# A change to a kernel

A Trainium2 kernel in raw Bass. Each change is traced through the code before it is run; then its result is given, and at the end why.

## The inputs

From the reference program:

~~~python
kernel_name = 'mk_decoder_postln_d4_seqx_r4_2c54ce'
~~~

The reference program's inputs, by name, type and shape:

~~~text
x: float32 [8, 256, 256]
ctx_1024: float32 [8, 120, 256]
fside_SxS2_0: float32 [256, 120]
mask_BxSxS2_ik1: int32 [8, 256, 120]
mask_BxS2_if0: int32 [8, 120]
L0_attn_Wq: float32 [256, 256]
L0_attn_bq: float32 [256]
L0_attn_Wk: float32 [256, 256]
L0_attn_bk: float32 [256]
L0_attn_Wv: float32 [256, 256]
L0_attn_bv: float32 [256]
L0_attn_Wo: float32 [256, 256]
L0_attn_bo: float32 [256]
L0_xattn_Wq: float32 [256, 256]
L0_xattn_bq: float32 [256]
L0_xattn_Wk: float32 [256, 256]
L0_xattn_bk: float32 [256]
L0_xattn_Wv: float32 [256, 256]
L0_xattn_bv: float32 [256]
L0_ffn_Wg: float32 [256, 8]
L0_ffn_W_in: float32 [8, 256, 1024]
L0_ffn_W_out: float32 [8, 512, 256]
L1_attn_w_lqkv: float32 [128, 384]
L1_attn_b_lqkv: float32 [384]
L1_attn_w_gqkv: float32 [128, 384]
L1_attn_b_gqkv: float32 [384]
L1_attn_w_comp: float32 [1024, 256]
L1_attn_b_comp: float32 [256]
L1_attn_w_lproj: float32 [128, 128]
L1_attn_b_lproj: float32 [128]
L1_attn_w_gproj: float32 [128, 128]
L1_attn_b_gproj: float32 [128]
L1_attn_w_gate: float32 [256, 2]
L1_attn_b_gate: float32 [2]
L1_xattn_WQ: float32 [16, 256, 16]
L1_xattn_WK: float32 [16, 256, 16]
L1_xattn_WV: float32 [16, 256, 16]
L1_xattn_WO: float32 [256, 256]
L1_ffn_weight: float32 [256, 256]
L1_ffn_bias: float32 [256]
L2_attn_proj_w: float32 [256, 768]
L2_attn_proj_b: float32 [768]
L2_attn_filter_time: float32 [2, 1, 512, 256]
L2_xattn_Wq: float32 [256, 256]
L2_xattn_bq: float32 [256]
L2_xattn_Wk: float32 [256, 256]
L2_xattn_bk: float32 [256]
L2_xattn_Wv: float32 [256, 256]
L2_xattn_bv: float32 [256]
L2_xattn_random_weights: float32 [256, 256]
L2_xattn_random_bias: float32 [256]
L2_ffn_router_W: float32 [256, 15]
L2_ffn_router_b: float32 [15]
L2_ffn_sW1: float32 [256, 256]
L2_ffn_sb1: float32 [256]
L2_ffn_sW2: float32 [256, 256]
L2_ffn_sb2: float32 [256]
L2_ffn_eW1: float32 [15, 256, 256]
L2_ffn_eb1: float32 [15, 256]
L2_ffn_eW2: float32 [15, 256, 256]
L2_ffn_eb2: float32 [15, 256]
L3_attn_Wq: float32 [256, 256]
L3_attn_bq: float32 [256]
L3_attn_Wk: float32 [256, 256]
L3_attn_bk: float32 [256]
L3_attn_Wv: float32 [256, 2048]
L3_attn_bv: float32 [2048]
L3_attn_gamma: float32 [256]
L3_attn_beta: float32 [256]
L3_xattn_Wq: float32 [256, 256]
L3_xattn_Wk: float32 [256, 256]
L3_xattn_Wv: float32 [256, 256]
L3_xattn_gq: float32 [16]
L3_xattn_bq: float32 [16]
L3_xattn_gk: float32 [16]
L3_xattn_bk: float32 [16]
L3_xattn_Wp: float32 [256, 256]
L3_xattn_bp: float32 [256]
L3_ffn_wqkv: float32 [2, 256, 1536]
L3_ffn_q_scale: float32 [2, 64]
L3_ffn_k_scale: float32 [2, 64]
L3_ffn_wo: float32 [2, 512, 256]
L3_ffn_ln_g: float32 [2, 256]
L3_ffn_ln_b: float32 [2, 256]
L3_ffn_w1: float32 [2, 256, 1364]
L3_ffn_b1: float32 [2, 1364]
L3_ffn_w2: float32 [2, 682, 256]
L3_ffn_b2: float32 [2, 256]
~~~

## The kernel

This version passes the check below. Parts that the changes do not touch are left out, as marked.

~~~python
from contextlib import ExitStack, contextmanager
import numpy as np
import concourse.bass as bass
from concourse import mybir
F32 = mybir.dt.float32
BF16 = mybir.dt.bfloat16
I32 = mybir.dt.int32
U32 = mybir.dt.uint32
ALU = mybir.AluOpType
ACT = mybir.ActivationFunctionType
AX = mybir.AxisListType
P = 128
B, L, D = 8, 256, 256
LC = 120
# ... lines 15 to 20 left out
KT = D // P
LN_EPS = 1e-5
MASKED = -1e30
class Names:
    pass
def signals_of_even_turns(sem):
    S = Names()
    S.x_copied = S.q_stored = sem("x_copied_or_q_stored")
    S.max_done = S.k_normed = sem("max_done_or_k_normed")
    S.probs_done = S.scalar_step = sem("probs_done_or_scalar_step")
    S.out_done = S.x_in_used = sem("out_done_or_x_in_used")
    S.out_stored = S.q_squared = sem("out_stored_or_q_squared")
    S.y_done = S.gate_stored = sem("y_done_or_gate_stored")
    S.residual_done = S.blank_done = sem("residual_done_or_blank_done")
    S.var_done = sem("var_done")
    S.rstd_done = sem("rstd_done")
    S.xT_done = sem("xT_done")
    S.vector_step = S.mu_done = sem("vector_step_or_mu_done")
    S.pool_step = sem("pool_step")
    S.aux_done = S.v_done = sem("aux_done_or_v_done")
    S.aux_stored = S.probsT_done = sem("aux_stored_or_probsT_done")
    S.hid_done = S.slots_loaded_0 = sem("hid_done_or_slots_loaded_0")
    S.hid_stored = S.slots_loaded_1 = sem("hid_stored_or_slots_loaded_1")
    S.x_normed = sem("x_normed")
    S.xT_stored = sem("xT_stored")
    S.stats_done = sem("stats_done")
    S.mean_done = sem("mean_done")
    S.y_added = S.gelu_done = sem("y_added_or_gelu_done")
    S.table_done = S.slots_loaded_2 = S.last_copied = sem("table_done_or_slots_loaded_2_or_last_copied")
    S.slot_done = S.k_stored = sem("slot_done_or_k_stored")
    S.hot_done = S.v_stored = sem("hot_done_or_v_stored")
    S.share_done = S.scores_done = sem("share_done_or_scores_done")
    S.shareT_done = S.oT_done = sem("shareT_done_or_oT_done")
    S.shareT_stored = S.oT_stored = sem("shareT_stored_or_oT_stored")
    S.row_turned = S.outT_stored = sem("row_turned_or_outT_stored")
    S.row_stored = S.out_turned = sem("row_stored_or_out_turned")
    S.inner_done = S.pair0_stored = sem("inner_done_or_pair0_stored")
    S.inner_stored = S.pair1_stored = sem("inner_stored_or_pair1_stored")
    S.back_summed = S.side_added = sem("back_summed_or_side_added")
    S.mid_stored = S.q_done = sem("mid_stored_or_q_done")
    S.mid_turned = S.k_done = sem("mid_turned_or_k_done")
    S.back_loaded_0 = S.sums_done = sem("back_loaded_0_or_sums_done")
    S.back_loaded_1 = S.k_squared = sem("back_loaded_1_or_k_squared")
    S.back_loaded_2 = S.q_summed = sem("back_loaded_2_or_q_summed")
    S.back_loaded_3 = S.k_summed = sem("back_loaded_3_or_k_summed")
    S.row_loaded_0 = S.rq_done = sem("row_loaded_0_or_rq_done")
    S.row_loaded_1 = S.rk_done = sem("row_loaded_1_or_rk_done")
    S.row_loaded_2 = S.q_rotated = sem("row_loaded_2_or_q_rotated")
    S.row_loaded_3 = S.gate_done = sem("row_loaded_3_or_gate_done")
    S.row_loaded_4 = S.xc_stored = sem("row_loaded_4_or_xc_stored")
    S.row_loaded_5 = S.sq_stored = sem("row_loaded_5_or_sq_stored")
    S.row_loaded_6 = S.spread_done = sem("row_loaded_6_or_spread_done")
    S.row_loaded_7 = S.root_done = sem("row_loaded_7_or_root_done")
    S.bias_loaded_0 = S.inverse_done = sem("bias_loaded_0_or_inverse_done")
    S.bias_loaded_1 = S.xc_scaled = sem("bias_loaded_1_or_xc_scaled")
    S.bias_loaded_2 = S.xn_stored = sem("bias_loaded_2_or_xn_stored")
    S.bias_loaded_3 = S.bias_added = sem("bias_loaded_3_or_bias_added")
    S.bias_loaded_4 = sem("bias_loaded_4")
    S.bias_loaded_5 = sem("bias_loaded_5")
    return S, [S.x_copied, S.bias_loaded_5], 52
def signals_of_odd_turns(sem):
    S = Names()
    S.qk_done = S.oT_stored = sem("odd_qk_done_or_oT_stored")
    S.q_stored = S.gk_done = sem("odd_q_stored_or_gk_done")
    S.k_stored = sem("odd_k_stored")
    S.v_done = sem("odd_v_done")
    S.v_stored = sem("odd_v_stored")
    S.scores_done = sem("odd_scores_done")
    S.max_done = S.gk_stored = sem("odd_max_done_or_gk_stored")
    S.probs_done = sem("odd_probs_done")
    S.probsT_done = sem("odd_probsT_done")
    S.probsT_stored = S.hid_done = sem("odd_probsT_stored_or_hid_done")
    S.out_done = sem("odd_out_done")
    S.y_done = sem("odd_y_done")
    S.residual_done = sem("odd_residual_done")
    S.var_done = S.k_normed = sem("odd_var_done_or_k_normed")
    S.rstd_done = S.q_squared = sem("odd_rstd_done_or_q_squared")
    S.xT_done = sem("odd_xT_done")
    S.vector_step = sem("odd_vector_step")
    S.scalar_step = S.back0_stored = sem("odd_scalar_step_or_back0_stored")
    S.pool_step = S.gv_done = sem("odd_pool_step_or_gv_done")
    S.aux_done = S.oT_done = sem("odd_aux_done_or_oT_done")
    S.aux_stored = S.gv_stored = sem("odd_aux_stored_or_gv_stored")
    S.hid_stored = S.back1_stored = sem("odd_hid_stored_or_back1_stored")
    S.x_normed = S.k_squared = sem("odd_x_normed_or_k_squared")
    S.side_added = sem("odd_side_added")
    S.xT_stored = sem("odd_xT_stored")
    S.q_done = S.cg_done = sem("odd_q_done_or_cg_done")
    S.k_done = S.cg_stored = sem("odd_k_done_or_cg_stored")
    S.q_rotated = S.pre_stats = sem("odd_q_rotated_or_pre_stats")
    S.q_turned = S.pre_mean = sem("odd_q_turned_or_pre_mean")
    S.stats_done = S.q_summed = sem("odd_stats_done_or_q_summed")
    S.mean_done = S.k_summed = sem("odd_mean_done_or_k_summed")
    S.y_added = S.rq_done = sem("odd_y_added_or_rq_done")
    S.sums_done = S.rk_done = sem("odd_sums_done_or_rk_done")
    S.spread_done = S.k_straight = sem("odd_spread_done_or_k_straight")
# ... lines 117 to 141 left out
    S.row_loaded_4 = sem("odd_row_loaded_4")
    S.row_loaded_5 = sem("odd_row_loaded_5")
    S.row_loaded_6 = sem("odd_row_loaded_6")
    S.row_loaded_7 = sem("odd_row_loaded_7")
# ... lines 146 to 149 left out
    S.bias_loaded_4 = sem("odd_bias_loaded_4")
    S.bias_loaded_5 = sem("odd_bias_loaded_5")
    S.gate_done = sem("odd_gate_done")
    return S, [S.qk_done, S.gate_done], 70
SPEC = {
# ... lines 155 to 169 left out
    9: [("wq", 2, 256), ("wk", 2, 256), ("wv", 2, 2048), ("bq", 1, 2), ("bk", 1, 2), ("bv", 1, 2048),
        ("gamma", 1, 256), ("beta", 1, 256)],
    10: [("wq", 2, 256), ("wk", 2, 256), ("wv", 2, 256), ("wp", 4, 256), ("bp", 1, 256), ("gq", 1, 1),
         ("bq", 1, 1), ("gk", 1, 1), ("bk", 1, 1)],
    11: [("wqkv", 4, 1536), ("wo", 8, 256), ("w1", 4, 1536), ("b1", 2, 12), ("w2", 12, 256),
# ... lines 175 to 181 stand in the diff
    return sum(tiles * cols for _, tiles, cols in SPEC[stage])
def weights_of(K, stage):
    at, out = PLACE[stage], {}
    assert at + words(stage) <= WEIGHT_WORDS, (stage, at + words(stage))
    for name, tiles, cols in SPEC[stage]:
        view = K.weights[:, at:at + tiles * cols].rearrange("p (k c) -> p k c", k=tiles)
        out[name] = view
        at += tiles * cols
    return out
# ... lines 191 to 217 left out
def start_weights(sp, K, stage):
    at = PLACE[stage]
    sp.dma_start(K.weights[:, at:at + words(stage)], K.packed[stage]).then_inc(K.weights_loaded, 16)
def weights_are_in(engine, K, stage):
    engine.wait_ge(K.weights_loaded, 16 * (K.stages.index(stage) + 1))
def follow_weights(sp, K, stage):
    weights_are_in(sp, K, stage)
    if K.stages.index(stage) + 1 < len(K.stages):
        start_weights(sp, K, K.stages[K.stages.index(stage) + 1])
# ... lines 227 to 232 left out
def signals_of_convolution(S):
# ... lines 234 to 248 left out
    N.xT_done = S.row_loaded_6
    N.xT_stored = S.row_loaded_5
    N.x_normed = S.row_loaded_4
    N.y_added = S.y_added
    return N
def signals_of_features(S):
# ... lines 255 to 260 stand in the diff
    N.k_rounded = S.row_loaded_0
# ... lines 262 to 282 left out
    N.vector_step = S.mid_turned
# ... lines 284 to 286 left out
    N.y_done = S.gelu_done
# ... lines 288 to 294 stand in the diff
            for part in list(left):
                steps, signals, start = part
                if at >= start:
                    K.S = signals
                    if next(steps, END) is END:
                        left.remove(part)
# ... lines 301 to 376 left out
def mm(nc, out, pairs):
    for i, (lhsT, rhs) in enumerate(pairs):
        ins = nc.tensor.matmul(out, lhsT, rhs, start=(i == 0), stop=(i == len(pairs) - 1))
    return ins
# ... lines 381 to 383 left out
class Chain:
    def __init__(self, engine, semaphore, done=0):
        self.engine, self.semaphore, self.done = engine, semaphore, done
    def __call__(self, ins):
        ins.then_inc(self.semaphore, 1)
        self.done += 1
        self.engine.wait_ge(self.semaphore, self.done)
# ... lines 391 to 418 left out
def pair_statistics(nc, v, K, t, p, before):
    S = K.S
    pair = slice(2 * p, 2 * p + 2)
# ... lines 422 to 440 left out
    def vector(v):
        if make_r:
            make_r(v, g)
        for p in range(GT // 2):
            pair_statistics(nc, v, K, t, p, 0)
        normalise_tiles(nc, v, K, t, g, 0, bank)
# ... lines 447 to 479 left out
def tail_pool(nc, pool, K, t, round=0):
    for p in range(GT // 2):
        pair = slice(2 * p, 2 * p + 2)
# ... lines 483 to 518 left out
def softmax_tensor(nc, pe, K, C, b, outT):
# ... lines 520 to 535 left out
    def products(u):
        pe.wait_ge(S.probsT_stored, u + 1)
        C.free(pe, u)
        n = u // C.group
        if u % C.group == 0 and n >= 2:
            pe.wait_ge(S.outT_stored, n - 1)
        for out, values, probs, start, stop in C.products(u, b.probsT[:, u % 2, :], K.bank[C.out_banks[n % 2]]):
            ins = nc.tensor.matmul(out, values, probs, start=start, stop=stop)
        ins.then_inc(S.out_done, 1)
# ... lines 545 to 584 left out
def softmax_vector(nc, v, K, C, b):
    S = K.S
    def store(u):
        v.wait_ge(S.probsT_done, u + 1)
        if u >= 2:
            v.wait_ge(S.out_done, u - 1)
        n = max(keys for _, keys, _ in C.turned(u))
        w = max(to for _, _, to in C.turned(u)) + P
        nc.vector.tensor_copy(b.probsT[0:n, u % 2, 0:w], K.bank[C.turn_banks[u % 2]][0:n, 0:w]
                              ).then_inc(S.probsT_stored, 1)
# ... lines 595 to 672 left out
def at_step(t, every, count):
    return t // every if t >= 0 and t % every == 0 and t // every < count else None
def heads_out(nc, K, A, weight, X, Z, least=None, heads_of=lambda n: slice(4 * n, 4 * n + 4)):
    S = K.S
    c = Names()
    H, HD, QUADS = 16, 16, 4
# ... lines 679 to 753 left out
def linear_attention(nc, K):
    W, S, A = weights_of(K, 0), K.S, Arena(K)
    H, HD = 16, 16
# ... lines 757 to 760 left out
    X, Y, Z = (4, 5), 6, 7
    above = K.weights[:, words(0):words(0) + 9 * 1024]
# ... lines 763 to 771 left out
    def sync(sp):
        follow_weights(sp, K, 0)
        fill = K.rows_in[0:40 * P, :].rearrange("(n p) c -> p n c", p=P)
        for k in range(KT):
            sp.dma_start(fill[:, :, k * P:(k + 1) * P], K.ident[:].unsqueeze(1).broadcast_to([P, 40, P])
                         ).then_inc(K.rows_cleared, 16)
        sp.dma_start(fill[:, :, D:D + 2], K.blank[:].unsqueeze(1).broadcast_to([P, 40, 2])
                     ).then_inc(K.rows_cleared, 16)
        sp.wait_ge(S.zeros_done, 1)
        sp.dma_start(K.rows_back[0:2 * T, :].rearrange("(n p) d -> p n d", p=P),
                     zeros.unsqueeze(1).broadcast_to([P, 2 * TILES, D])).then_inc(K.back_cleared, 16)
        sp.wait_ge(K.back_cleared, 16)
        yield
# ... lines 785 to 811 left out
    def tensor(pe):
        def project(w, b, done):
            if 3 * b:
                pe.wait_ge(S.v_stored, b)
            if w is W["wk"]:
                pe.wait_ge(S.q_stored, b + 1)
            for m in range(KT):
                ins = mm(nc, K.bank[Y][:, m * L:(m + 1) * L],
                         [(w[:, k, m * P:(m + 1) * P], K.x_feat[:, k, b * L:(b + 1) * L]) for k in range(KT)])
            ins.then_inc(done, 1)
# ... lines 822 to 843 left out
        def products(u):
# ... lines 845 to 995 left out
        residual(i)
# ... lines 997 to 1006 stand in the diff
        if not keys:
            ready(pe, b)
        for m in range(KT):
            ins = mm(nc, K.bank[c.KEYS if keys else c.Q][:, m * width:(m + 1) * width],
                     [(w[:, k, m * P:(m + 1) * P], x[:, k, :]) for k in range(KT)])
        ins.then_inc(S.k_done if keys else S.q_done, 1)
    def values(pe, b):
        if b:
            pe.wait_ge(S.v_stored, b)
        mm(nc, K.bank[c.V][0:LC, 0:D],
           [(K.ctx_feat[:, k, b * LC:(b + 1) * LC], W["wv"][:, k, :]) for k in range(KT)]).then_inc(S.v_done, 1)
# ... lines 1018 to 1026 left out
    def turn_probs(pe, b):
# ... lines 1028 to 1030 left out
        for i in range(2):
            ins = nc.tensor.transpose(K.bank[c.TURNED][0:LC, i * P:(i + 1) * P], c.probs[:, b % 2, i, :], K.ident[:])
# ... lines 1033 to 1044 stand in the diff
            pe.wait_ge(S.xT_stored, b)
        batch_turn(nc, pe, K, b, c.X)
# ... lines 1047 to 1056 left out
        batch_store(nc.scalar.copy, a, K, b, c.X)
    def store_values(v, b):
# ... lines 1059 to 1065 stand in the diff
            v.wait_ge(S.probs_done, b - 1)
        nc.vector.tensor_reduce(c.neg_max[:, b % 2, :], scores_from(b), AX.X, ALU.max, negate=True
                                ).then_inc(S.max_done, 1)
    def store_probs(v, b):
# ... lines 1070 to 1072 left out
        nc.vector.tensor_copy(c.probsT[0:LC, b % 2, :], K.bank[c.TURNED][0:LC, 0:L]).then_inc(S.probsT_stored, 1)
# ... lines 1074 to 1076 left out
        nc.vector.reciprocal(c.inverse[:, b % 2, :], c.den[:, b % 2, :]).then_inc(S.sums_done, 1)
# ... lines 1078 to 1102 left out
    def sync(sp):
        sp.dma_start(mask, K.mask.rearrange("(i p) k -> p i k", p=P)).then_inc(K.mask_loaded, 16)
        sp.wait_ge(earlier.residual_done, B)
        follow_weights(sp, K, 1)
        yield
    def gpsimd(p):
        p.wait_ge(K.mask_loaded, 16)
        yield
        for t in range(STEPS):
            if (b := at_step(t - 2, 1, B)) is not None:
                batch_power(nc, p, K, c.tail, b)
            if (b := at_step(t, 1, B)) is not None:
                if b >= 2:
                    p.wait_ge(S.max_done, b - 1)
                tiles = mask[:, 2 * b:2 * b + 2, :]
                nc.gpsimd.tensor_scalar(gone[:, b % 2, :, :], tiles, 0.0, -1e10, ALU.is_equal, ALU.mult
                                        ).then_inc(S.gate_done, 1)
            yield
# ... lines 1121 to 1217 left out
def linear_and_cross(nc, K):
    earlier = K.S
    first = linear_attention(nc, K)
    K.S_next = signals_after_linear(earlier)
    K.S = K.S_next
    second = cross_attention(nc, K, first, earlier)
    K.S = earlier
    run_stages(nc, K, first, second, 35)
def mixture_top2(nc, K):
    W, S, A = weights_of(K, 2), K.S, Arena(K)
    E, TOP, HT, ROW, SETS = 8, 2, 4, 258, 3
    CAPACITY = -(-2 * T * 5 // (E * 4))
    EACH = CAPACITY // P
    assert CAPACITY == EACH * P
    ALL = TOP * TILES * E
    PARTS = [(e, first, n) for e in range(E) for first, n in ((0, 3), (3, EACH - 3))]
    GROUPED, RING = len(PARTS), 4
# ... lines 1235 to 1257 left out
    def row_of(q, i):
        e, first, _ = PARTS[q]
# ... lines 1260 to 1262 left out
    with turn(nc, K) as block:
# ... lines 1264 to 1318 left out
        def _(pe):
            def turn_row(j):
                q, i = tiles[j]
                e, first, _ = PARTS[q]
# ... lines 1323 to 1527 left out
def local_global_attention(nc, K):
    W, S, A = weights_of(K, 3), K.S, Arena(K)
    H, HD = 8, 16
# ... lines 1531 to 1537 left out
    probs, probsT = A(3, 2, 3 * P), A(2, 2, 3 * P)
# ... lines 1539 to 1558 left out
    with turn(nc, K) as block:
# ... lines 1560 to 1587 left out
        def _(pe):
# ... lines 1589 to 1656 left out
            def products(u):
# ... lines 1658 to 1746 left out
        def _(a):
            def store_qk(b):
# ... lines 1749 to 1754 left out
                nc.scalar.activation(qT[:, b % 2, :], K.bank[YA][:, 0:L], ACT.Identity, bias=qk_bias[:, 0:1],
                                     scale=-HD ** -0.5)
# ... lines 1757 to 1960 left out
def quant_buffers(K):
    at = HIGH + words(5)
    q = Names()
    q.w16 = K.weights[:, at:at + KT * D // 2].bitcast(BF16).rearrange("p (k d) -> p k d", k=KT)
# ... lines 1965 to 1970 stand in the diff
    H, HD = 16, 16
    QUADS, LEAD, RING = 4, 4, 4
# ... lines 1973 to 1975 left out
    SCORES, TURNED, X, Y, Z = (0, 1), (2, 3), (4, 5), 6, 7
    qT, kz, vh = A(2, KT, L), A(2, 2, KT, LC), A(3, H, 32)
    probs, probsT = A(RING, 2, 2, 2, LC), A(2, 2, 2 * L)
# ... lines 1979 to 1988 stand in the diff
                p.wait_ge(S.max_done, u + 1)
# ... lines 1990 to 2001 left out
        def _(pe):
            def project(b, keys):
                if keys:
                    pe.wait_ge(S.q_stored, b + 1)
                elif b:
                    pe.wait_ge(S.v_stored, b)
                x, width, w = ((K.ctx_feat[:, :, b * LC:(b + 1) * LC], LC, W["wk"]) if keys else
                               (K.x_feat[:, :, b * L:(b + 1) * L], L, W["wq"]))
                for m in range(KT):
                    ins = mm(nc, K.bank[Y][:, m * width:(m + 1) * width],
                             [(w[:, k, m * P:(m + 1) * P], x[:, k, :]) for k in range(KT)])
                ins.then_inc(S.k_done if keys else S.q_done, 1)
            def project_v(b):
                pe.wait_ge(S.k_stored, b + 1)
                mm(nc, K.bank[Y][0:LC, 0:D],
                   [(K.ctx_feat[:, k, b * LC:(b + 1) * LC], W["wv"][:, k, :]) for k in range(KT)]).then_inc(S.v_done, 1)
# ... lines 2018 to 2041 left out
            def products(u):
                b, n = divmod(u, QUADS)
                pe.wait_ge(S.pair0_stored, u + 1)
                pe.wait_ge(S.pair1_stored, u + 1)
                if n == 0:
                    pe.wait_ge(S.v_stored, b + 1)
                c.free(pe, u)
                for j in range(4):
                    ins = nc.tensor.matmul(c.out_rows(u, j), vh[0:LC, b % 3, 4 * n + j, :],
                                           probsT[0:LC, u % 2, j // 2, j % 2 * L:(j % 2 + 1) * L], start=True, stop=True)
                ins.then_inc(S.out_done, 1)
            weights_are_in(pe, K, 4)
            for t in range(STEPS):
# ... lines 2055 to 2065 left out
                if (u := at_step(t - LEAD - 3, 1, UNITS)) is not None:
                    products(u)
# ... lines 2068 to 2070 left out
                    turn_probs(u)
                if (b := at_step(t - BACK - 6, QUADS, B)) is not None:
# ... lines 2073 to 2078 stand in the diff
                a.wait_ge(S.q_done, b + 1)
                if b >= 2:
# ... lines 2081 to 2087 left out
            def store_probs(u):
                if u >= 2:
                    a.wait_ge(S.out_done, u - 1)
                for r, stored in enumerate((S.pair0_stored, S.pair1_stored)):
                    a.wait_ge(S.probsT_done, 2 * u + r + 1)
                    nc.scalar.copy(probsT[0:LC, u % 2, r, :], K.bank[TURNED[r]][0:LC, :]).then_inc(stored, 1)
# ... lines 2094 to 2108 left out
        def _(v):
# ... lines 2110 to 2117 left out
            def store_v(b):
                v.wait_ge(S.v_done, b + 1)
# ... lines 2120 to 2123 left out
                nc.vector.tensor_copy(vh[0:LC, b % 3, :, 0:HD], K.bank[Y][0:LC, 0:D].rearrange("p (h d) -> p h d", h=H)
                                      ).then_inc(S.v_stored, 1)
            def add_side(u):
# ... lines 2127 to 2137 left out
                nc.vector.tensor_reduce(neg_max[:, u % RING, :], probs[:, u % RING, :, :, :, :].rearrange(
                    "p r i s k -> p (r i s) k"), AX.X, ALU.max, negate=True).then_inc(S.max_done, 1)
            def peak(b):
# ... lines 2141 to 2146 stand in the diff
            v.wait_ge(S.vector_step, 1)
            for t in range(STEPS):
# ... lines 2149 to 2160 left out
                if (b := at_step(t - 2, QUADS, B)) is not None:
                    store_v(b)
# ... lines 2163 to 2169 stand in the diff
    then(nc.vector.tensor_scalar(power.bitcast(I32), tmp.bitcast(I32), 0x7F800000, None, ALU.bitwise_and))
    then(nc.vector.tensor_scalar(power, power, 2.0 ** -6, 1.5 * 2.0 ** 20, ALU.max, ALU.mult))
    then(nc.vector.tensor_tensor(tmp, tmp, power, ALU.add))
    return nc.vector.tensor_tensor(dst, tmp, power, ALU.subtract)
def quantised_linear(nc, K, later):
    W, S, A = weights_of(K, 5), K.S, Arena(K)
# ... lines 2176 to 2191 stand in the diff
            p.wait_ge(S.k_rounded, b + 1)
            nc.gpsimd.tensor_tensor(scaled[:, b % 2, :, :], scaled[:, b % 2, :, :], power[:, b % 2, :, :], ALU.add
                                    ).then_inc(S.pool_step, 1)
            p.wait_ge(S.pool_step, b + 1)
            if b >= 2:
                p.wait_ge(S.y_done, b - 1)
            nc.gpsimd.tensor_tensor(x16[:, b % 2, :, :], scaled[:, b % 2, :, :], power[:, b % 2, :, :], ALU.subtract
# ... lines 2199 to 2214 stand in the diff
                pe.wait_ge(later.xT_stored, b - 4)
            for i in range(2):
                ins = mm(nc, K.bank[Y][:, i * D:(i + 1) * D],
                         [(x16[:, b % 2, k, i * P:(i + 1) * P], q.w16[:, k, :]) for k in range(KT)])
            ins.then_inc(S.y_done, 1)
# ... lines 2220 to 2226 left out
        nc.tensor.transpose(K.bank[PEAKS[0]][0:2, 0:P], q.peaks, K.ident[:]).then_inc(S.aux_done, 1)
        pe.wait_ge(S.spread_done, 1)
        nc.tensor.transpose(K.bank[PEAKS[1]][:, 0:2], spread_peaks[0:2, :], K.ident[0:2, 0:2]).then_inc(S.aux_done, 1)
        for t in range(STEPS):
# ... lines 2231 to 2238 stand in the diff
            if b >= 2:
                a.wait_ge(S.xn_stored, b - 1)
            nc.scalar.activation(scaled[:, b % 2, :, :], K.x_feat[:, :, b * L:(b + 1) * L], ACT.Copy, scale=q.scale[:, 0:1]
                                 ).then_inc(S.xc_scaled, 1)
# ... lines 2243 to 2250 stand in the diff
    def vector(v):
        then = Chain(v, S.vector_step)
        def magnitude(b):
            v.wait_ge(S.xc_scaled, b + 1)
            x = scaled[:, b % 2, :, :]
            then(nc.vector.tensor_scalar(x, x, 448.0, -448.0, ALU.min, ALU.max))
            then(nc.vector.tensor_scalar(power[:, b % 2, :, :].bitcast(I32), x.bitcast(I32), 0x7F800000, None,
                                         ALU.bitwise_and))
            nc.vector.tensor_scalar(power[:, b % 2, :, :], power[:, b % 2, :, :], 2.0 ** -6, 1.5 * 2.0 ** 20,
                                    ALU.max, ALU.mult).then_inc(S.k_rounded, 1)
# ... lines 2261 to 2270 left out
        nc.vector.tensor_reduce(q.peaks[:, 0:1], q.peak, AX.X, ALU.max).then_inc(S.max_done, 1)
# ... lines 2272 to 2277 left out
        nc.vector.tensor_scalar(q.scale, q.scale, 448.0, 448.0, ALU.mult, ALU.min).then_inc(S.inverse_done, 1)
        v.wait_ge(S.inverse_done, 1)
        then(nc.vector.reciprocal(q.back, q.scale))
        then(nc.vector.tensor_tensor(q.out_scale, q.back[:, 0:1], q.back[:, 1:2], ALU.mult))
        for t in range(STEPS):
            for part in range(PARTS):
                if part == 2 and (b := at_step(t - 1, 1, B)) is not None:
# ... lines 2285 to 2294 stand in the diff
    program.end = A.at
    return program
def dft_matrices():
    n, k = np.arange(L)[:, None], np.arange(L)[None, :]
    angle = np.pi * ((2 * k + 1) * n % (4 * L)) / (2 * L)
# ... lines 2300 to 2318 stand in the diff
            for f in range(2):
# ... lines 2320 to 2322 left out
                for which, op in ((0, ALU.subtract), (1, ALU.add)):
# ... lines 2324 to 2330 stand in the diff
                combine(2 * b)
# ... lines 2332 to 2339 left out
    def tensor(pe):
        def project(b, e):
            if b:
                pe.wait_ge(S.q_stored, 3 * (b - 1) + e + 1)
            if e == 0:
                pe.wait_ge(earlier.xT_stored, max(b + 1, 2))
            for i in range(2):
                ins = mm(nc, K.bank[GATES[e]][:, i * D:(i + 1) * D],
                         [(K.x_feat[:, k, b * L + i * P:b * L + (i + 1) * P], W["proj"][:, k, e * D:(e + 1) * D])
                          for k in range(KT)])
            ins.then_inc(S.qk_done, 1)
        def filters(s):
            for m in range(4):
                ins = mm(nc, K.bank[3 + 2 * s + m % 2][:, m // 2 * D:(m // 2 + 1) * D],
                         [(W["dft"][:, k, m * P:(m + 1) * P], W["taps"][:, 2 * s + k, :]) for k in range(2)])
            ins.then_inc(S.aux_done, 1)
# ... lines 2356 to 2382 left out
        def turn_x(b):
            if b:
                pe.wait_ge(S.xT_stored, b)
# ... lines 2386 to 2395 stand in the diff
            if (b := at_step(t, 1, B)) is not None:
                forward(b, 0)
            yield
            if (b := at_step(t + 1, 1, B)) is not None and b:
                project(b, 0)
# ... lines 2401 to 2414 left out
            if (b := at_step(t, 1, B)) is not None:
# ... lines 2416 to 2429 stand in the diff
                yield
            if (b := at_step(t - 2, 1, B)) is not None:
                batch_store(nc.scalar.copy, a, K, b, X)
            yield
    def vector(v):
# ... lines 2435 to 2459 left out
        def residual(b):
# ... lines 2461 to 2465 left out
            nc.vector.tensor_tensor(x2, x2, y.rearrange("p (i d) -> p i d", i=2), ALU.add
# ... lines 2467 to 2473 stand in the diff
        for t in range(STEPS):
# ... lines 2475 to 2496 left out
    program = Names()
    program.sync, program.gpsimd, program.tensor, program.scalar, program.vector = sync, gpsimd, tensor, scalar, vector
    program.end = A.at
# ... lines 2500 to 2512 stand in the diff
        sp.wait_ge(earlier.residual_done, B)
        follow_weights(sp, K, 7)
        yield
    def gpsimd(p):
        nc.gpsimd.memset(quarter, float(np.pi / 2)).then_inc(S.pool_step, 1)
        for _ in range(PARTS):
            yield
        for t in range(STEPS):
            if (b := at_step(t - 2, 1, B)) is not None:
                batch_power(nc, p, K, c.tail, b)
            for _ in range(PARTS):
                yield
    def tensor(pe):
        weights_are_in(pe, K, 7)
        pe.wait_ge(earlier.q_stored, 3 * B)
# ... lines 2528 to 2547 left out
        for t in range(STEPS):
# ... lines 2549 to 2556 left out
            if (b := at_step(t - 1, 1, B)) is not None:
                if b:
                    pe.wait_ge(S.probs_done, b)
                else:
                    pe.wait_ge(earlier.probs_done, 4 * B)
# ... lines 2562 to 2569 stand in the diff
                if b == 0:
                    pe.wait_ge(earlier.y_added, B)
                c.turn_x(pe, b)
            for _ in range(PARTS):
                yield
    def scalar(a):
# ... lines 2576 to 2584 left out
        def cosines(b):
# ... lines 2586 to 2588 left out
            nc.scalar.activation(c.q[:, b % 2, :, :], whole[:, b % 2, :, queries], ACT.Sin, bias=quarter,
                                 scale=-TWO_PI).then_inc(S.q_stored, 1)
            nc.scalar.activation(c.k[:, b % 2, :, :], whole[:, b % 2, :, keys], ACT.Sin, bias=quarter,
                                 scale=-TWO_PI).then_inc(S.k_stored, 1)
# ... lines 2593 to 2615 left out
    def vector(v):
# ... lines 2617 to 2635 left out
        nc.vector.tensor_tensor(biases, K.bank[2][:, 0:2 * KT].rearrange("p (n m) -> p n m", n=2),
                                W["br"].broadcast_to([P, 2, KT]), ALU.add).then_inc(S.vector_step, 1)
        v.wait_ge(S.vector_step, 1)
# ... lines 2639 to 2645 left out
        for t in range(STEPS):
# ... lines 2647 to 2649 left out
                c.normalise(v, b)
            if (b := at_step(t - 1, 1, B)) is not None:
# ... lines 2652 to 2659 stand in the diff
                yield
    program = Names()
    program.sync, program.gpsimd, program.tensor, program.scalar, program.vector = sync, gpsimd, tensor, scalar, vector
    program.end = A.at
    return program
def quantised_to_features(nc, K):
# ... lines 2666 to 2676 stand in the diff
    W, S, A = weights_of(K, 8), K.S, Arena(K)
    E, TOP, ROW = 15, 3, 258
    ALL = TOP * TILES * E
    TILED = (TOP * T - E) // P + E
    RING, ROWS, SETS, REGS = 4, 8, 6, 8
    above = words(8)
# ... lines 2683 to 2701 left out
    used, first, ends, ones = A(E), A(E), A(E), A(E)
# ... lines 2703 to 3061 left out
def grouped_attention(nc, K):
    W, S, A = weights_of(K, 9), K.S, Arena(K)
    H, HD = 8, 32
# ... lines 3065 to 3068 left out
    TB, X, Y = (4, 5), 6, 7
    qT, kT, xs = A(2, KT, L), A(2, KT, L), A(2, KT, L)
    vh, xn = A(2, 2, H, HD), A(2, 2, D)
    probs, probsT = A(2, 2, 2 * L), A(2, 2, 2 * L)
    outT, o, y = A(2, L), A(2, 2, H, HD), A(2, 2, D)
    wv, bv = A(KT, D), A(D)
# ... lines 3075 to 3077 left out
    scale, shift = A(KT), A(KT)
# ... lines 3079 to 3086 left out
    with turn(nc, K) as block:
# ... lines 3088 to 3110 left out
        def _(pe):
# ... lines 3112 to 3122 left out
            def project(kind, w, b):
                take(kind, b)
                for m in range(KT):
                    ins = mm(nc, K.bank[Y][:, m * L:(m + 1) * L],
                             [(w[:, k, m * P:(m + 1) * P], xs[:, b % 2, k, :]) for k in range(KT)])
                ins.then_inc(S.aux_done, 1)
# ... lines 3129 to 3374 left out
def sigmoid_attention(nc, K):
    W, S, A = weights_of(K, 10), K.S, Arena(K)
    H, HD, PAD = 16, 16, 32
# ... lines 3378 to 3381 left out
    X, Y, Z = (4, 5), 6, 7
# ... lines 3383 to 3670 left out
def local_attention(nc, K, W, layer):
    S, A = K.S, Arena(K)
    H, HD, PAIRS = 8, 64, 4
# ... lines 3674 to 4023 left out
def local_ffn(nc, K, W, layer, last):
    S, A = K.S, Arena(K)
    HT, LEAD, RING = 6, 6, 4
# ... lines 4027 to 4029 left out
    MEAN, VAR, Y, TURN = 4, 5, 6, 7
# ... lines 4031 to 4205 left out
            def products(n):
                b, f = divmod(n, HT)
                v.wait_ge(S.gelu_done, n + 1)
                if f == 0 and b >= 2:
                    v.wait_ge(S.y_done, b - 1)
                rows = slice(0, P if f < HT - 1 else PART)
                nc.vector.scalar_tensor_tensor(out=hid[rows, b % 2, f, :], in0=K.bank[n % RING][rows, 0:L],
                                               scalar=W["b1"][rows, layer, f:f + 1], in1=gelu[rows, n % 2, :],
                                               op0=ALU.add, op1=ALU.mult).then_inc(S.hid_stored, 1)
# ... lines 4215 to 4443 left out
~~~

## The check

Each version is built for the chip and then run in the instruction-level simulator with its race detector on. The run must end, and the outputs must be finite and agree with the reference within bounds. A version can fail by a data race, a semaphore race, a deadlock, NaN or inf, wrong values, a read of memory that it has not written, or a refusal by the build. The simulator fills memory that was never written with NaN and refuses most reads of bytes that still belong to an earlier tile.

## Change 1, to the kernel above

~~~diff
--- before.py
+++ after.py
@@ -175,7 +175,7 @@
          ("b2", 2, 256), ("qs", 2, 64), ("ks", 2, 64), ("lg", 2, 2), ("lb", 2, 2), ("rot", 2, 256)],
 }
 HIGH = 24592
-PLACE = {0: 0, 1: HIGH, 2: 0, 3: HIGH, 4: 0, 5: HIGH, 6: 0, 7: HIGH, 8: 0, 9: 17984, 10: 0, 11: 4096}
+PLACE = {0: 0, 1: HIGH, 2: 0, 3: HIGH, 4: 0, 5: HIGH, 6: 2288, 7: 17904, 8: 0, 9: 17984, 10: 0, 11: 4096}
 WEIGHT_WORDS = 28208
 WORK_WORDS = 14544
 def words(stage):
@@ -255,6 +255,7 @@
     N = Names()
     N.aux_done = S.row_loaded_3
     N.aux_stored = S.row_loaded_2
+    N.row_loaded_4 = S.row_loaded_4
     N.gate_done = S.row_loaded_1
     N.hid_stored = S.hid_stored
     N.k_done = S.k_done
@@ -288,7 +289,7 @@
     return N
 PARTS = 7
 END = object()
-def run_three(nc, K, programs):
+def run_programs(nc, K, programs):
     def interleave(parts):
         at, left = 0, list(parts)
         while left:
@@ -997,10 +998,11 @@
 def one_head(nc, K, A, W, scores_from, ready=lambda pe, b: None):
     S = K.S
     c = Names()
-    c.q, c.k, c.v = A(2, KT, L), A(2, KT, LC), A(3, D)
+    c.q, c.k, c.v = A(2, KT, L), A(2, KT, LC), [A(D) for _ in range(3)]
     c.probs, c.probsT = A(2, 2, LC), A(2, L)
     c.neg_max, c.den, c.inverse = A(2, 2), A(2, 2), A(2, 2)
     c.tail = tail_buffers2(A)
+    c.values_stored = B
     c.Q, c.KEYS, c.V, c.SCORES, c.TURNED, c.Y, c.X = range(7)
     def project(pe, w, b, keys):
         x, width = (K.ctx_feat[:, :, b * LC:(b + 1) * LC], LC) if keys else (K.x_feat[:, :, b * L:(b + 1) * L], L)
@@ -1033,12 +1035,12 @@
         ins.then_inc(S.probsT_done, 1)
     def products(pe, b):
         pe.wait_ge(S.probsT_stored, b + 1)
-        pe.wait_ge(S.v_stored, b + 1)
+        pe.wait_ge(S.v_stored, c.values_stored if c.values_stored < B else b + 1)
         if b:
             pe.wait_ge(S.residual_done, b)
         for i in range(2):
             ins = mm(nc, K.bank[c.Y][:, i * D:(i + 1) * D],
-                     [(c.probsT[0:LC, b % 2, i * P:(i + 1) * P], c.v[0:LC, b % 3, :])])
+                     [(c.probsT[0:LC, b % 2, i * P:(i + 1) * P], c.v[b % len(c.v)][0:LC, :])])
         ins.then_inc(S.y_done, 1)
     def turn_x(pe, b):
         if b:
@@ -1059,7 +1061,7 @@
         v.wait_ge(S.v_done, b + 1)
         if b >= 3:
             v.wait_ge(S.y_done, b - 2)
-        nc.vector.tensor_tensor(c.v[0:LC, b % 3, :], K.bank[c.V][0:LC, 0:D], W["bv"][0:LC, 0, :], ALU.add
+        nc.vector.tensor_tensor(c.v[b % 3][0:LC, :], K.bank[c.V][0:LC, 0:D], W["bv"][0:LC, 0, :], ALU.add
                                 ).then_inc(S.v_stored, 1)
     def maxima(v, b):
         if b >= 2:
@@ -1965,6 +1967,9 @@
     small = K.weights[:, at + KT * D // 2:at + KT * D // 2 + 32]
     q.peak, q.peaks, q.most, q.scale, q.back = small[:, 0:B], small[:, 8:10], small[:, 10:11], small[:, 12:14], small[:, 14:16]
     q.out_scale = small[:, 16:17]
+    q.w_peaks, q.w_scales = small[:, 18:20], small[:, 20:22]
+    q.above = K.weights[:, PLACE[6] + words(6) + 7 * 1024:PLACE[6] + words(6) + 10 * 1024]
+    assert PLACE[4] + words(4) <= PLACE[6] and PLACE[6] + words(6) + 10 * 1024 <= PLACE[7]
     return q
 def side_attention(nc, K):
     W, S, A = weights_of(K, 4), K.S, Arena(K)
@@ -1979,10 +1984,16 @@
     neg_max, parity = A(RING, 8), A(2)
     c = heads_out(nc, K, A, W["wo"], X, Z)
     q, next_w = quant_buffers(K), weights_of(K, 5)["w"]
+    w_scaled, w_power = q.above[:, 0:512], q.above[:, 512:1024]
+    w_most, w_spread = q.above[:, 1024:1025], q.above[:, 1032:1032 + P]
+    w_peak_found, w_peak_turned, w_peak_spread = S.bias_loaded_4, S.bias_loaded_5, S.row_loaded_6
+    w_chained = S.row_loaded_7
     with turn(nc, K) as block:
         @block.sync
         def _(sp):
             follow_weights(sp, K, 4)
+            follow_weights(sp, K, 5)
+            follow_weights(sp, K, 6)
         @block.gpsimd
         def _(p):
             def subtract(u):
@@ -2073,6 +2084,12 @@
                     c.turn_x(pe, b)
                 if (b := at_step(t - BACK - 3, QUADS, B)) is not None:
                     c.turn_o(pe, b)
+                if t == 4:
+                    pe.wait_ge(w_peak_found, 1)
+                    nc.tensor.transpose(K.bank[Z][0:2, 0:P], q.w_peaks, K.ident[:]).then_inc(w_peak_turned, 1)
+                if t == 6:
+                    pe.wait_ge(w_peak_spread, 1)
+                    nc.tensor.transpose(K.bank[Z][:, P:P + 2], w_spread[0:2, :], K.ident[0:2, 0:2]).then_inc(w_peak_turned, 1)
         @block.scalar
         def _(a):
             def store_q(b):
@@ -2141,6 +2158,7 @@
                 v.wait_ge(S.x_normed, b + 1)
                 nc.vector.tensor_reduce(q.peak[:, b:b + 1], K.x_tok[:, 2 * b:2 * b + 2, :].rearrange("p i d -> p (i d)"),
                                         AX.X, ALU.max, apply_absolute_value=True)
+            then = Chain(v, w_chained)
             weights_are_in(v, K, 4)
             nc.vector.tensor_reduce(parity, K.head_mask[:].rearrange("p (h s) -> p s h", s=2), AX.X, ALU.add
                                     ).then_inc(S.vector_step, 1)
@@ -2163,7 +2181,21 @@
                 if t == 3:
                     weights_are_in(v, K, 5)
                     nc.vector.tensor_reduce(q.peaks[:, 1:2], next_w.rearrange("p k d -> p (k d)"), AX.X, ALU.max,
-                                            apply_absolute_value=True)
+                                            apply_absolute_value=True).then_inc(S.vector_step, 1)
+                    v.wait_ge(S.vector_step, 2)
+                    nc.vector.tensor_copy(q.w_peaks, q.peaks[:, 1:2].broadcast_to([P, 2])).then_inc(w_peak_found, 1)
+                if t == 5:
+                    v.wait_ge(w_peak_turned, 1)
+                    then(nc.vector.tensor_reduce(w_most[0:2, :], K.bank[Z][0:2, 0:P], AX.X, ALU.max))
+                    nc.vector.tensor_copy(w_spread[0:2, :], w_most[0:2, :].broadcast_to([2, P])).then_inc(w_peak_spread, 1)
+                if t == 7:
+                    v.wait_ge(w_peak_turned, 2)
+                    then(nc.vector.tensor_scalar(q.w_scales, K.bank[Z][:, P:P + 2], 1e-12, None, ALU.max))
+                    then(nc.vector.reciprocal(q.w_scales, q.w_scales))
+                    then(nc.vector.tensor_scalar(q.w_scales, q.w_scales, 448.0, 448.0, ALU.mult, ALU.min))
+                if t == 8:
+                    then(round_to_e4m3(nc, then, q.w16.rearrange("p k d -> p (k d)"), next_w.rearrange("p k d -> p (k d)"),
+                                       q.w_scales[:, 0:1], w_scaled, w_power))
 def round_to_e4m3(nc, then, dst, src, scale, tmp, power):
     then(nc.vector.tensor_scalar(tmp, src, scale, 448.0, ALU.mult, ALU.min))
     then(nc.vector.tensor_scalar(tmp, tmp, -448.0, None, ALU.max))
@@ -2176,16 +2208,14 @@
     q = quant_buffers(K)
     tail = tail_buffers2(A)
     x16, y16 = A(2, KT, L, dt=BF16), A(2, 2, D, dt=BF16)
-    above = K.weights[:, words(6) + 7 * 1024:words(6) + 10 * 1024]
+    above = q.above
     scaled = above[:, 0:1024].rearrange("p (n k t) -> p n k t", n=2, k=KT)
     power = above[:, 1024:2048].rearrange("p (n k t) -> p n k t", n=2, k=KT)
-    w_scaled = above[:, 2048:2560].rearrange("p (k t) -> p k t", k=KT)
-    w_power = above[:, 2560:3072].rearrange("p (k t) -> p k t", k=KT)
     spread_peaks = A(P)
     STEPS = B + 3
     Y, X, PEAKS = 7, 2, (0, 1)
     def sync(sp):
-        follow_weights(sp, K, 5)
+        weights_are_in(sp, K, 7)
         yield
     def gpsimd(p):
         def rounded(b):
@@ -2199,16 +2229,16 @@
                                     ).then_inc(S.xn_stored, 1)
         for t in range(STEPS):
             for part in range(PARTS):
-                if part == 0 and (b := at_step(t - 1, 1, B)) is not None:
+                if part == 0 and (b := at_step(t - 1, 1, B)) is not None and b != 1:
                     rounded(b)
+                if part == 0 and t == 1:
+                    rounded(1)
                 if part == 1 and (b := at_step(t - 1, 1, B)) is not None:
                     batch_power(nc, p, K, tail, b)
                 yield
     def tensor(pe):
         def products(b):
             pe.wait_ge(S.xn_stored, b + 1)
-            if b == 0:
-                pe.wait_ge(S.root_done, 1)
             if b:
                 pe.wait_ge(S.bias_added, b)
             if b >= 5:
@@ -2231,8 +2261,10 @@
             for part in range(PARTS):
                 if part == 0 and (b := at_step(t - 2, 1, B)) is not None:
                     turn_x(b)
-                if part == 2 and (b := at_step(t - 1, 1, B)) is not None:
+                if part == 2 and (b := at_step(t - 1, 1, B)) is not None and b != 1:
                     products(b)
+                if part == 6 and t == 1:
+                    products(1)
                 yield
     def scalar(a):
         def scale_x(b):
@@ -2243,8 +2275,10 @@
         a.wait_ge(S.inverse_done, 1)
         for t in range(STEPS):
             for part in range(PARTS):
-                if part == 4 and (b := at_step(t, 1, B)) is not None:
+                if part == 4 and (b := at_step(t, 1, B)) is not None and b != 1:
                     scale_x(b)
+                if part == 5 and t == 0:
+                    scale_x(1)
                 if part == 0 and (b := at_step(t - 2, 1, B)) is not None:
                     batch_store(nc.scalar.copy, a, K, b, X)
                 yield
@@ -2285,10 +2319,10 @@
                     residual(b)
                 if part == 3 and (b := at_step(t - 1, 1, B)) is not None:
                     batch_normalise(nc, v, K, tail, b)
-                if part == 5 and (b := at_step(t, 1, B)) is not None:
+                if part == 5 and (b := at_step(t, 1, B)) is not None and b != 1:
                     magnitude(b)
                 if part == 6 and t == 0:
-                    round_to_e4m3(nc, then, q.w16, W["w"], q.scale[:, 1:2], w_scaled, w_power).then_inc(S.root_done, 1)
+                    magnitude(1)
                 yield
     program = Names()
     program.sync, program.gpsimd, program.tensor, program.scalar, program.vector = sync, gpsimd, tensor, scalar, vector
@@ -2300,19 +2334,19 @@
     forward = np.concatenate([np.cos(angle), -np.sin(angle)], axis=1)
     inverse = np.concatenate([np.cos(angle).T, -np.sin(angle).T], axis=0) / L
     return forward.astype(np.float32), inverse.astype(np.float32)
-def long_convolution(nc, K, first, earlier):
+def long_convolution(nc, K, first, earlier, values_ahead):
     W, S, A = weights_of(K, 6), K.S, Arena(K, first.end)
     ORDER, STEPS = 2, B + 4
+    FILTERS, STORED = (0, PARTS + 3), (PARTS - 1, PARTS + 4)
     GATES, HALVES, BACK, X = (0, 1, 2), (3, 4), (5, 6), 7
     gates = A(2, ORDER + 1, 2 * D)
-    above = K.weights[:, words(6):words(6) + 7 * 1024]
+    above = K.weights[:, PLACE[6] + words(6):PLACE[6] + words(6) + 7 * 1024]
     filt = above[:, 0:3 * 1024].rearrange("p (s f d) -> p s f d", s=ORDER, f=2)
     part = above[:, 3 * 1024:5 * 1024].rearrange("p (f w d) -> p f w d", f=2, w=2)
     spec = above[:, 5 * 1024:7 * 1024].rearrange("p (r n d) -> p r n d", r=2, n=4)
     tail = tail_buffers2(A)
     def sync(sp):
         sp.wait_ge(earlier.residual_done, B)
-        follow_weights(sp, K, 6)
         yield
     def gpsimd(p):
         def combine(q):
@@ -2324,7 +2358,7 @@
                     ins = nc.gpsimd.tensor_tensor(spec[:, q % 2, f + 2 * which, :], part[:, f, which, 0:D],
                                                   part[:, f, which, D:2 * D], op)
                 ins.then_inc(S.pool_step, 1)
-        for _ in range(PARTS):
+        for _ in range(3 * PARTS):
             yield
         for t in range(STEPS):
             if (b := at_step(t, 1, B)) is not None:
@@ -2386,10 +2420,11 @@
             pe.wait_ge(earlier.bias_added, min(b + 5, B))
             batch_turn(nc, pe, K, b, X)
         weights_are_in(pe, K, 6)
-        for s in range(ORDER):
-            filters(s)
-        for _ in range(PARTS):
+        for tick in range(3 * PARTS):
+            if tick in FILTERS:
+                filters(FILTERS.index(tick))
             yield
+        pe.wait_ge(values_ahead, 4)
         for e in range(ORDER + 1):
             project(0, e)
         for t in range(STEPS):
@@ -2416,14 +2451,16 @@
                 forward(b, 1)
             yield
     def scalar(a):
-        for s in range(ORDER):
+        def store_filters(s):
             a.wait_ge(S.aux_done, s + 1)
             for f in range(2):
                 bank = K.bank[3 + 2 * s + f]
                 nc.scalar.copy(filt[:, s, f, 0:2 * D], bank[:, :])
                 ins = nc.scalar.copy(filt[:, s, f, 2 * D:3 * D], bank[:, 0:D])
             ins.then_inc(S.aux_stored, 1)
-        for _ in range(PARTS):
+        for tick in range(3 * PARTS):
+            if tick in STORED:
+                store_filters(STORED.index(tick))
             yield
         for t in range(STEPS):
             for _ in range(6):
@@ -2467,7 +2504,7 @@
                                     ).then_inc(S.residual_done, 1)
             batch_statistics(nc, v, K, tail, b)
         weights_are_in(v, K, 6)
-        for _ in range(PARTS):
+        for _ in range(3 * PARTS):
             yield
         for e in range(ORDER + 1):
             store_gates(0, e)
@@ -2500,13 +2537,66 @@
     return program
 TWO_PI = 2 * np.pi
 ROUND = 1.5 * 2 ** 23
-def random_feature_attention(nc, K, first, earlier):
+def feature_values(nc, K, quantised):
+    W, S = weights_of(K, 7), K.S
+    PAIRS, BANKS = B // 2, (0, 1)
+    MADE, STORED, BIASED = {11: (0, 1), 15: (2, 3)}, {12: (0, 1), 16: (2, 3)}, {17: (0, 1, 2, 3)}
+    ahead = Names()
+    at = PLACE[7] + words(7) + 1920
+    assert at + B * D <= HIGH
+    ahead.values = K.weights[:, at:at + B * D].rearrange("p (b d) -> p b d", b=B)
+    ahead.copied = S.row_loaded_4
+    biased = S.v_stored
+    def sync(sp):
+        yield
+    def tensor(pe):
+        def project(n):
+            if n < 2:
+                pe.wait_ge(quantised.inverse_done, 1)
+            else:
+                pe.wait_ge(ahead.copied, n - 1)
+            for i in range(2):
+                b = 2 * n + i
+                ins = mm(nc, K.bank[BANKS[n % 2]][0:LC, i * D:(i + 1) * D],
+                         [(K.ctx_feat[:, k, b * LC:(b + 1) * LC], W["wv"][:, k, :]) for k in range(KT)])
+            ins.then_inc(S.v_done, 1)
+        weights_are_in(pe, K, 7)
+        for tick in range(18):
+            for n in MADE.get(tick, ()):
+                project(n)
+            yield
+    def scalar(a):
+        def store(n):
+            a.wait_ge(S.v_done, n + 1)
+            nc.scalar.copy(ahead.values[0:LC, 2 * n:2 * n + 2, :].rearrange("p b d -> p (b d)"),
+                           K.bank[BANKS[n % 2]][0:LC, :]).then_inc(ahead.copied, 1)
+        for tick in range(18):
+            for n in STORED.get(tick, ()):
+                store(n)
+            yield
+    def gpsimd(p):
+        def add_bias(n):
+            p.wait_ge(ahead.copied, n + 1)
+            pair = ahead.values[0:LC, 2 * n:2 * n + 2, :]
+            nc.gpsimd.tensor_tensor(pair, pair, W["bv"][0:LC, :, :].broadcast_to([LC, 2, D]), ALU.add).then_inc(biased, 1)
+        weights_are_in(p, K, 7)
+        for tick in range(18):
+            for n in BIASED.get(tick, ()):
+                add_bias(n)
+            yield
+    def vector(v):
+        yield
+    ahead.sync, ahead.gpsimd, ahead.tensor, ahead.scalar, ahead.vector = sync, gpsimd, tensor, scalar, vector
+    return ahead
+def random_feature_attention(nc, K, first, earlier, ahead):
     W, S, A = weights_of(K, 7), K.S, Arena(K, first.end)
     quarter, biases = A(1), A(2, KT)
     turns, whole = A(2, KT, L + LC), A(2, KT, L + LC)
     turned, folded = A(2, KT, D), A(2, KT, D)
     scored = lambda b: K.bank[c.SCORES][:, 0:2 * LC].rearrange("p (i k) -> p i k", i=2)
     c = one_head(nc, K, A, W, scored, lambda pe, b: pe.wait_ge(earlier.xT_stored, b + 1))
+    c.values_stored = B // 2
+    c.v = [ahead.values[:, b, :] for b in range(B)]
     STEPS = B + 5
     queries, keys = slice(0, L), slice(L, L + LC)
     def sync(sp):
@@ -2562,8 +2652,6 @@
                 c.scores(pe, b)
             if (b := at_step(t - 2, 1, B)) is not None:
                 c.turn_probs(pe, b)
-            if (b := at_step(t, 1, B)) is not None:
-                c.values(pe, b)
             if (b := at_step(t - 2, 1, B)) is not None:
                 c.products(pe, b)
             if (b := at_step(t - 4, 1, B)) is not None:
@@ -2652,8 +2740,6 @@
                 top_scores(b)
             if (b := at_step(t, 1, B)) is not None:
                 fractions(b)
-            if (b := at_step(t, 1, B)) is not None:
-                c.store_values(v, b)
             if (b := at_step(t - 2, 1, B)) is not None:
                 c.residual(v, b)
             for _ in range(PARTS):
@@ -2666,11 +2752,13 @@
     S = K.S
     S2, S3 = signals_of_convolution(S), signals_of_features(S)
     first = quantised_linear(nc, K, S2)
+    K.S = S3
+    ahead = feature_values(nc, K, S)
     K.S = S2
-    second = long_convolution(nc, K, first, S)
+    second = long_convolution(nc, K, first, S, ahead.copied)
     K.S = S3
-    third = random_feature_attention(nc, K, second, S2)
-    run_three(nc, K, [(first, S, 0), (second, S2, 2 * PARTS), (third, S3, 11 * PARTS - 1)])
+    third = random_feature_attention(nc, K, second, S2, ahead)
+    run_programs(nc, K, [(first, S, 0), (second, S2, 0), (ahead, S3, 0), (third, S3, 11 * PARTS - 1)])
 def taken_along(nc, K):
     return
 def mixture_top3(nc, K):
~~~

### Trace

1. The hunks in order.
- PLACE: stage 6 moves to 2288 and stage 7 to 17904.
- `signals_of_features` gains `N.row_loaded_4`. `run_three` is renamed `run_programs`.
- `one_head`: `c.v` becomes a list, and `values_stored` is added.
- `quant_buffers`: adds `w_peaks`, `w_scales` and `above`.
- `side_attention`: earlier loads of stages 6 and 7, weight peak through bank Z (7), rounding into `q.w16`; semaphores `bias_loaded_4/5`, `row_loaded_6/7`, `vector_step`.
- `quantised_linear`: batch 1 is moved earlier, and the rounding and the `root_done` wait go.
- `long_convolution`: starts at 0, with filters at ticks 0 and 10 and a wait on `values_ahead`.
- `feature_values` is new: banks 0 and 1, `v_done`, `row_loaded_4`, `v_stored`.
- `random_feature_attention`: takes values from `ahead` and drops its own.

2. Places. `quant_buffers` asserts that stage 4 ends by 2288 and that stage 6 plus 10*1024 ends by 17904. `feature_values` asserts that `at + B * D <= HIGH`, where B*D = 2048. Stage 5 stays at 24592, with `q.w16` (256 words) and `small` (32 words) behind it. `small` columns 18:20 and 20:22 do not meet 16:17. The convolution's `above` takes 7*1024 words behind stage 6 and `q.above` the next 3*1024. The regions are disjoint.

3. Weight loads. In `side_attention`, SP waits for stage 4 and starts 5, waits for 5 and starts 6, waits for 6 and starts 7. Each DMA is issued only after the full count of the previous one, so each multiple of 16 names one load, as the Trainium skill on DMA semaphores asks. The quantised `sync` only waits for 7. Stage 8 is started by the features' `follow_weights(sp, K, 7)` after `earlier.residual_done` reaches B. No load is repeated or skipped.

4. Weight peak in `side_attention`. At t=3, `q.peaks[:, 1:2]` is written and `vector_step` goes from 1 to 2, waited on before the copy into `w_peaks`. At t=4, PE waits for `w_peak_found` 1 and writes `bank[Z][0:2, 0:P]`. At t=5, Vector waits for `w_peak_turned` 1, then reduces and spreads. At t=6, PE writes `bank[Z][:, P:P+2]`; at t=7, Vector waits for 2 and reads. Could bank Z be in use by `heads_out` then? `turn_o` comes at `t - BACK - 3`; the value of BACK and the other uses of Z are in left-out lines. The `Chain` on `row_loaded_7` serialises the scale and the rounding, and the last rounding write is itself inside `then(...)`. Nothing printed contradicts this part.

5. Batch 1 in `quantised_linear`. ACT: scale_x(0) at tick 4, scale_x(1) at 5. Vector: magnitude(0) at 5, magnitude(1) at 6. Pool: rounded(0) then rounded(1) at 7, with counts b+1. PE: products(0) at 9, products(1) at 13, the latter waiting for `bias_added` 1 from residual(0) at tick 9. Slots are b % 2, so batches 0 and 1 do not share one. scale_x(2), at tick 18, waits for `xn_stored` 1. Is the removed `root_done` wait needed? `q.w16` is now written in the previous turn, so there is no such writer left in this one.

6. Deadlock in `feature_values`. PE project(0) and project(1) at tick 11 wait for `inverse_done`. ACT stores them at 12. PE project(2) and project(3) at 15 wait for `copied` 1 and 2, and ACT stores at 16. Pool adds the biases at 17. Convolution project(0, e) on banks 0..2 comes at tick 21 behind `pe.wait_ge(values_ahead, 4)`. All producers stand before their consumers, and banks 0 and 1 are freed before the gates take them. No cycle is visible here.

7. Value consumers. `products` in the features waits for `v_stored` 4, and Pool increments `biased = S.v_stored` once per pair, four times. Index `b % len(c.v)` is b % 8 there and b % 3 in cross attention, which matches `c.v[b % 3]` in `store_values`. The removed `c.values` and `c.store_values` go together. This closes.

8. Which semaphore is `ahead.copied`? It is `S.row_loaded_4` of S3, and the new line is `N.row_loaded_4 = S.row_loaded_4`, S being the turn's own names. Who else holds that semaphore? In `signals_of_convolution(S)`, called with the same S, the printed line is `N.x_normed = S.row_loaded_4`. So S2.x_normed and S3.row_loaded_4 are one hardware counter within one turn, and nothing clears it between the programs, which run interleaved.

9. Counts. By tick 16 ACT has added four increments, and PE's `wait_ge(values_ahead, 4)` at tick 21 requires all four before the first convolution projection. The counter is therefore 4 before the convolution normalises anything. The convolution's tail turns its output through `batch_turn(nc, pe, K, b, X)`, beside `N.xT_done` and `N.xT_stored`; its body is left out. The use of the name is shown in `peak`: `v.wait_ge(S.x_normed, b + 1)` precedes a read of batch b of `K.x_tok`. A wait of that form before the transposes reads: b=0 needs 1 and finds 4; b=3 needs 4 and finds 4; b=4 needs 5 and is met by the normalisation of batch 0; b=7 needs 8 and is met by that of batch 3. Each turn can pass four batches early.

10. Does another wait cover it? The printed waits of the convolution's `turn_x` are `xT_stored` b, which concerns the earlier turn's evacuation, and `earlier.bias_added`, which concerns the quantised stage. Neither is produced by the convolution's normalisation. Other PE waits such as `q_stored` concern gates, and their position relative to normalise(b) on Vector is in left-out lines. The PE transpose would read `x_tok` of batch b without an order against the write that finishes it.

11. Is it a semaphore race rather than a data race? The ACT increments all precede PE's wait for 4, and the convolution's normalisation depends on projections after that wait, so the two groups of increments are ordered. The wait is met deterministically, just too soon. The exposed fault is the unordered access to `x_tok`.

12. Weighing. Places, loads, the early batch and the value path hold on the printed lines. The collision of `x_normed` with `row_loaded_4` shifts the convolution's normalise-to-transpose handshake by four. A data race on the token tile is the forecast, with a semaphore race as the second choice; the left-out body of `batch_turn` is what remains uncertain.

Verdict before the run: it fails with a data race (chance of passing: 10 in 100).

### Result

The version failed with a data race.

~~~text
RaceCondition: Single-core race (core 0)
READ(x_tok) without proper synchronization with prior op WRITE(x_tok) which is DVE instruction #1788, but this READ is only synchronized with DVE instructions through #1786.
Prior Instruction I-11915 : DVE TensorTensor wait:S[odd_y_added_or_rq_done]>=8 out=[dt.float32@x_tok_set+3584:[[4096, 128], [1, 512]]] in=[dt.float32@x_tok_set+3584:[[4096, 128], [1, 512]], dt.float32@work_set+3752:[[14544, 128], [1, 512]]] op=AluOpType.add  update:S[odd_bias_loaded_2]++1
Current Instruction I-10908 :  PE Matmult wait:S[odd_row_loaded_4]>=8 out=[dt.float32@bank7_set:[[512, 128], [1, 128]]] in=[dt.float32@ident_set:[[128, 128], [1, 128]], dt.float32@x_tok_set+3584:[[4096, 128], [1, 128]]] start_tensor_calc=True stop_tensor_calc=True is_transpose=True tile_size=(128, 128) tile_position=(0, 0) 
~~~

## Trying a fix

Steps 8 and 9 found it. `odd_row_loaded_4` is the shared counter. PE instruction I-10908 waits there for 8, and `ahead.copied` supplies four. Offset 3584 is 7*512, batch 7, which DVE instruction I-11915 writes. `root_done`, which the change stopped using in this turn, can carry the copies instead.

~~~diff
--- before.py
+++ after.py
@@ -256,5 +256,5 @@
     N.aux_done = S.row_loaded_3
     N.aux_stored = S.row_loaded_2
-    N.row_loaded_4 = S.row_loaded_4
+    N.values_copied = S.root_done
     N.gate_done = S.row_loaded_1
     N.hid_stored = S.hid_stored
@@ -2546,5 +2546,5 @@
     assert at + B * D <= HIGH
     ahead.values = K.weights[:, at:at + B * D].rearrange("p (b d) -> p b d", b=B)
-    ahead.copied = S.row_loaded_4
+    ahead.copied = S.values_copied
     biased = S.v_stored
     def sync(sp):
~~~

`x_normed` again counts only the convolution's normalisations, while four copies count on `root_done`, whose one printed increment and wait in `quantised_linear` the change removed. The waits for `n - 1`, `n + 1` and 4 keep their counts. Another user of `root_done` in this turn, in left-out lines, is unlikely, since the earlier version used it in this same turn. The run had reached the last convolution batch, so a further race is most likely in what follows, mainly the features; that is the larger risk. Chance of passing: 84 in 100.

The patched version passed the check.

The run confirms that moving the four copy increments to `root_done` closes the race, and that no second fault showed up to the end of the check; the patched version was not run on a chip. It cures the fault: both edits only choose the semaphore, and no wait, overlap or part of the change is given up. That `root_done` has no other user in this turn was a guess at left-out lines, and the pass supports it.

## Why change 1 failed

For a wait for at least a count, an increment that the wait did not count is safe when it is ordered after the wait or after the increments that the wait counted. The four copy increments are ordered before the convolution's normalisations, so neither holds and they stand in for increments that the wait meant to count. In the printed lines before the change, no program beside the convolution counted copies on the semaphore of `x_normed`, so its count meant normalised batches alone.

A run on a chip would be exposed too: the Trainium skill's architecture page says that engines synchronise only through semaphores, so PE could transpose unfinished tokens.

The trace in hindsight. The forecast was right. Steps 8 and 9 decided it: the shared counter and the shift by four hold. Step 9 rested on the form of the `batch_turn` wait, whose body is left out; the message settles it with the threshold of 8. Step 10 could not see the order on Vector; the message shows synchronisation only through #1786, before write #1788. The report names batch 7 alone, and PE had passed the transposes of the earlier batches without one. So "Each turn can pass four batches early" in step 9 holds for this wait taken alone, and the unordered read that step 10 claims for any batch b is shown only for the last; for the earlier batches that claim was too broad, since other waits, in lines left out, must have ordered them in this run. Step 11's choice of a data race over a semaphore race agrees with what was reported first. Step 4 left bank Z open over unseen lines; the patched version keeps that code and passes in the simulator.

To carry over. When a new program joins others interleaved on one set of signals, list every name bound to the semaphore it takes, in each aliasing function, and add up against each threshold all increments that are ordered neither after the wait nor after the increments it means to count.
